# A change to a kernel

A Trainium2 kernel in raw Bass. Each change is traced through the code before it is run; then its result is given, and at the end why.

## The inputs

From the reference program:

~~~python
kernel_name = 'mk_adj_seq_d2_adj_r2_1f9991'
~~~

The reference program's inputs, by name, type and shape:

~~~text
x: float32 [16, 512, 256]
adj: int32 [16, 512, 512]
L0_gnn_Wq: float32 [2, 128, 256]
L0_gnn_bq: float32 [2, 128]
L0_gnn_Wk: float32 [2, 128, 256]
L0_gnn_bk: float32 [2, 128]
L0_gnn_Wc: float32 [2, 256, 256]
L0_gnn_ln_g: float32 [2, 256]
L0_gnn_ln_b: float32 [2, 256]
L1_gnn_Wq: float32 [256, 256]
L1_gnn_bq: float32 [256]
L1_gnn_Wk: float32 [256, 256]
L1_gnn_bk: float32 [256]
L1_gnn_Wv: float32 [256, 256]
L1_gnn_bv: float32 [256]
L1_gnn_Wo: float32 [256, 256]
L1_gnn_bo: float32 [256]
L1_gnn_gamma: float32 [256]
L1_gnn_beta: float32 [256]
~~~

## The kernel

This version passes the check below. Parts that the changes do not touch are left out, as marked.

~~~python
from contextlib import ExitStack
import concourse.bass as bass
from concourse import mybir
P = 128
NB, N, D = 16, 512, 256
F = 128
H, HD = 8, 32
NT = N // P
DC = D // P
LN_EPS = 1e-5
L0_SCALE = float(F) ** -0.5 / 256
L1_SCALE = float(HD) ** -0.5 / 256
MASKED = -1e33
UP = 16.0
NONE_LEFT = 1e28
SUM_FLOOR = 0.5
DMA_HEADS = ()
LOOP_SLOTS = [("H", 1, "i"), ("H", 2, "i"), ("H", 3, "i"), ("L", 0, "i+2"), ("H", 4, "i"), ("H", 5, "i"),
              ("H", 6, "i"), ("H", 7, "i"), ("H", 0, "i+1"), ("L", 1, "i+2")]
LOOPS = NB - 2
LOOP_TILES = len(LOOP_SLOTS) * NT
TAIL_SLOTS = [("H", h, "i") for h in range(1, 8)] + [("H", h, "i+1") for h in range(8)]
AHEAD = 4
SBANKS = 3
LOOP_JOBS = [
# ... lines 26 to 47 left out
    ("QK", (1, 0), "i+2", 1, (30, 30)),
    ("R", None, "i", 1, (30,)),
    ("OG", (2, 0), "i", 1, (31, 32, 33)),
    ("XW", (1, 0), "i+2", 1, (31, 37)),
    ("V", (1, 2), "i+1", 0, (35, 38)),
    ("VS", None, "i+1", 0, (39, 39)),
    ("WO", (2, 1), "i", 0, (36, 36)),
    ("F", None, "i", 0, (37, 38, 39)),
]
PRO_BLOCKS = [
    (3, [("L", 0, 0), ("L", 0, 1)],
     [("SX", None, 0, 0), ("SX", None, 1, 0), ("S", None, 0, 0), ("QK", (0, 1), 0, 0), ("XW", (2, 0), 0, 0)],
     [("D", None, 0, 0, (0,)),
      ("B", (1, 2), 0, 0, (5,)),
      ("M", None, 1, 0, (0,)),
      ("YH", None, 1, 0, (7,)),
      ("AV", (0, 1), 0, 0, (2, 2, 3, 3)),
      ("RS", None, 0, 0, (3,)),
      ("AV", (1, 0), 1, 0, (7, 7, 7, 7)),
      ("QK", (1, 2), 1, 0, (0, 0)),
# ... lines 68 to 98 left out
TAIL_JOBS = [
# ... lines 100 to 115 left out
    ("F", None, "i", 0, (33, 34, 35)),
    ("RE", None, "i+1", 0, (36,)),
    ("R", None, "i+1", 0, (42,)),
    ("OG", (2, 0), "i+1", 0, (43, 45, 46)),
    ("R", None, "i+1", 1, (59,)),
    ("OG", (1, 2), "i+1", 1, (59, 59, 59)),
    ("WO", (1, 2), "i+1", 0, (59, 59)),
]
PRO_TILES = NT * sum(len(slots) for _, slots, _, _ in PRO_BLOCKS)
PARTS = {"AV": 4, "OG": 3, "R": 1, "N": 1, "S": 1, "B": 1, "D": 1, "M": 1, "YH": 1,
         "RS": 1, "SY": 1, "G": 2, "SX": 2, "RE": 1, "F": 3, "VS": 2}
DVE_TILES, LAST_DVE_TILES = (3,), (1, 3)
def graph_attention(nc, x, adj, l0, l1, out):
    fp32, fp16, bf16, i32 = mybir.dt.float32, mybir.dt.float16, mybir.dt.bfloat16, mybir.dt.int32
    ALU, ACT = mybir.AluOpType, mybir.ActivationFunctionType
    x_v = x.rearrange("b (t p) d -> b p t d", p=P)
# ... lines 132 to 134 left out
    with ctx:
        def sb(name, shape, dt=fp32):
            return ctx.enter_context(nc.sbuf_tensor(name, shape, dt))
        def sem(name):
            return ctx.enter_context(nc.semaphore(name))
        wq0 = sb("wq0", [P, 2, 2, DC, F], fp16)
        wk0 = sb("wk0", [P, 2, 2, DC, F], fp16)
        wc0 = sb("wc0", [P, 2, 2, DC, D], fp16)
        wq1 = sb("wq1", [P, 2, DC, D], fp16)
        wk1 = sb("wk1", [P, 2, DC, D], fp16)
        wv1 = sb("wv1", [P, 2, DC, D], fp16)
        wo1 = sb("wo1", [P, DC, D])
        bq0 = sb("bq0", [P, 2])
        bk0 = sb("bk0", [P, 2])
        bq1 = sb("bq1", [P, DC])
        bk1 = sb("bk1", [P, DC])
        gain_up = sb("gain_up", [P, 2, DC])
        gain_c = sb("gain_c", [P, 2, DC])
# ... lines 153 to 175 left out
        stack = sb("stack", [P, H, 2, N], fp16)
        v1 = sb("v1", [P, NT, D])
        v_pairs = sb("v_pairs", [P, 2, NT, (DMA_HEADS[-1] - DMA_HEADS[0] + 1) * HD if DMA_HEADS else HD], fp16)
        pt_h = sb("pt_h", [P, 4, NT, N])
        rb = sb("rb", [P, N])
        ot = sb("ot", [P, 2, N])
        y_f = sb("y_f", [P, NT, D])
        masked_s = sb("masked_s", [P, 4, N])
        probs = sb("probs", [P, 4, N])
        p_pairs = sb("p_pairs", [P, 4, 2, N], fp16)
        nm_l = sb("nm_l", [P, 2, NT])
        nm_h = sb("nm_h", [P, H, NT])
        sum_l = sb("sum_l", [P, 2, NT])
# ... lines 189 to 202 left out
        adj_spare = masks[2][:].rearrange("p t n -> p (t n)").bitcast(i32).rearrange("p (t n) -> p t n", t=2)
        adj_next = stack[:].rearrange("p h a n -> p (h a n)").bitcast(i32)[:, 0:NT * N] \
            .rearrange("p (t n) -> p t n", t=NT)
        raw_flat = pt_h[:].rearrange("p h t n -> p (h t n)")
        raw, at = {}, 0
        for name, width in (("wq0", 2 * DC * F), ("wk0", 2 * DC * F), ("wc0", 2 * DC * D),
                            ("wq1", DC * D), ("wk1", DC * D), ("wv1", DC * D)):
            raw[name] = raw_flat[:, at:at + width]
            at += width
        ps_s = [ctx.enter_context(nc.psum_tensor(f"ps_s{n}", [P, N], fp32)) for n in range(SBANKS)]
        ps_t = [ctx.enter_context(nc.psum_tensor(f"ps_t{n}", [P, NT, P], fp32)) for n in range(2)]
        ps_j = [ctx.enter_context(nc.psum_tensor(f"ps_j{n}", [P, N], fp32)) for n in range(3)]
        bounce = nc.dram_tensor("bounce", [DC, 4, HD, 4, N], fp16).ap()
        weights_in = sem("weights_in")
# ... lines 217 to 225 left out
        done = {j: sem(f"{j}_done") for j in
                ("QK", "AV", "XW", "Q", "K", "V", "O", "RB", "WO")}
# ... lines 228 to 236 left out
        lo_ready = {j: sem(f"{j}_lo_ready") for j in "QK"}
        bounced = [[sem(f"{j}_bounced{c}") for c in range(DC)] for j in "QK"]
        stacked = [sem(f"stacked{c}") for c in range(DC)]
        some_ready, r_l_ready = sem("some_ready"), sem("r_l_ready")
        r_h_ready, r_wide_ready = sem("r_h_ready"), sem("r_wide_ready")
        rb_ready, ot_ready = sem("rb_ready"), sem("ot_ready")
        y_ready = {s: sem(f"y_ready_{s}") for s in "LF"}
        stats_ready = {s: sem(f"stats_ready_{s}") for s in "LF"}
        aggregated = {s: sem(f"aggregated_{s}") for s in "LF"}
        moments_ready = {s: sem(f"moments_ready_{s}") for s in "LF"}
        rstd_ready = {s: sem(f"rstd_ready_{s}") for s in "LF"}
        normed = {s: sem(f"normed_{s}") for s in "LF"}
        gained = {s: sem(f"gained_{s}") for s in "LF"}
# ... lines 250 to 253 left out
        FIRST = 2
# ... lines 255 to 257 left out
        N_BIASES_IN = 3
        N_WEIGHTS_IN = 2 + 2 * 3
        def by_dma(kind, n, b):
            return b >= 2 if kind == "L" else n in DMA_HEADS
        def count(slots, dma):
            return sum(by_dma(*slot) == dma for slot in slots)
        PRO_SLOTS = [slot for _, slots, _, _ in PRO_BLOCKS for slot in slots]
        def slots_before(i):
            return len(PRO_SLOTS) + len(LOOP_SLOTS) * i
        def named(rows, graph_of):
            return [tuple(graph_of.get(v, v) if isinstance(v, str) else v for v in row) for row in rows]
        def graphs(i):
            return {"i": i, "i+1": i + 1, "i+2": i + 2, "i+3": i + 3}
        def before_loop(i, dma):
            return count(PRO_SLOTS, dma) + count(named(LOOP_SLOTS, graphs(0)), dma) * i
        LAST_COPIED = before_loop(LOOPS, False) + count(named(TAIL_SLOTS[:-H], graphs(LOOPS)), False)
        def nth(b, l):
            if isinstance(b, int) and b + l == 1:
                return 2 if l else 1
            return 2 * b + l
        def l_buffer(b, l):
            return 1 if isinstance(b, int) and (b, l) == (1, 0) else l
        def q_and_k(b, l):
            if isinstance(b, int) and (b, l) == (1, 0):
                return xt2[:, 0], xt2[:, 1]
            return qt0[:], kt0[:]
        def by_dve(o, r):
            return r in (LAST_DVE_TILES if isinstance(o, int) and o >= LAST_COPIED else DVE_TILES)
        def copied(o, r):
            mine = [t for t in range(NT) if by_dve(o, t) == by_dve(o, r)]
            before = o * (len(DVE_TILES) if by_dve(o, r) else NT - len(DVE_TILES))
            if isinstance(o, int) and o >= LAST_COPIED:
                more = (o - LAST_COPIED) * (len(LAST_DVE_TILES) - len(DVE_TILES))
                before += more if by_dve(o, r) else -more
            return copied_dve if by_dve(o, r) else copied_act, before + mine.index(r) + 1
        def scores_bank(pos):
            return pos % SBANKS if pos < LOOP_TILES - 1 else 1
        def scores_since(pos):
            return next(d for d in range(1, LOOP_TILES) if scores_bank((pos - d) % LOOP_TILES) == scores_bank(pos))
        def x_tile(b):
            return x2 if isinstance(b, int) and b == 1 else x0
        def x_loaded(b):
            if early(b, 2):
                return (x_in, 16) if b == 0 else (x1_in, 16)
            return x_in, 16 * b
        def adj_tile(b, h):
            if early(b, 2):
                return (adj_t[:], adj_spare)[h] if b == 0 else adj_next[:, 2 * h:2 * h + 2]
            return adj_t[:]
        def adj_loaded(b, h):
            if early(b, 2):
                return (adj_in, 32) if b == 0 else (adj1_in, 32)
            return adj_in, 16 * (2 * b + h - 1)
        def early(number, n):
            return isinstance(number, int) and number < n
        def settle(eng):
            eng.sem_inc(waits_passed, 1)
# ... lines 315 to 325 left out
            def before_loop_body(i):
                if i == 0:
                    return from_prologue
                return block(0, (), (0, 0), jobs=named(LOOP_JOBS, graphs(i - 1))).in_bank
            def body(i):
                g = graphs(i)
                walk(block(slots_before(i), named(LOOP_SLOTS, g), (before_loop(i, False), before_loop(i, True)),
                           jobs=named(LOOP_JOBS, g), last=before_loop_body(i), before=True, after=("H", 1, g["i+1"]),
                           prev=("H", 0, i)))
# ... lines 335 to 355 left out
            def occupy(self, name, banks, b, l, half):
                if banks is None:
                    return ()
                if name == "B":
                    before = sum((self.in_bank.get(bank, ()) for bank in banks), ())
                    self.in_bank.update({bank: ((name, b, l, 0),) for bank in banks})
                    return before
                side = half // 2 if name in ("AV", "OG") else half
                before = self.in_bank.get(banks[side], ())
                self.in_bank[banks[side]] = ((name, b, l, side),)
                return before
            def ordinal(self, s, kind, n, b):
                dma = by_dma(kind, n, b)
                return self.ords[dma] + (-1 if s < 0 else count(self.slots[:s], dma))
# ... lines 370 to 383 left out
            def tiles_at(self, k, ahead):
                first = not self.before and k == 0
                ks = range(0 if first else k + ahead, k + ahead + 1)
                return [t for t in map(self.tile, ks) if t is not None]
            def slot_of(self, kind, n, b):
                for s, (kind_, n_, b_) in enumerate(self.slots):
                    same_graph = b is b_ or (isinstance(b, int) and isinstance(b_, int) and b == b_)
                    if (kind_, n_) == (kind, n) and same_graph:
                        return self.q0 + s
                return self.q0 - 1
            def ordinal_of(self, kind, n, b):
                for s, (kind_, n_, b_) in enumerate(self.slots):
                    same_graph = b is b_ or (isinstance(b, int) and isinstance(b_, int) and b == b_)
                    if (kind_, n_) == (kind, n) and same_graph:
                        return self.ordinal(s, kind, n, b)
                return self.ordinal(-1, kind, n, b)
            def late_jobs(self, k):
                got = list(self.jobs.get(k - 1, ()))
                return got + (list(self.jobs.get(k, ())) if k >= self.n - 1 else [])
        PART_PAIRS = ((0, 0), (0, 1), (1, 0))
        split_weights = [
            [(raw["wq0"][:, l * DC * F:(l + 1) * DC * F], lambda a, l=l: wq0[:, a, l].rearrange("p c f -> p (c f)"), F),
             (raw["wk0"][:, l * DC * F:(l + 1) * DC * F], lambda a, l=l: wk0[:, a, l].rearrange("p c f -> p (c f)"), F),
             (raw["wc0"][:, l * DC * D:(l + 1) * DC * D], lambda a, l=l: wc0[:, a, l].rearrange("p c f -> p (c f)"), D)]
            for l in range(2)]
        split_weights += [[
            (raw["wq1"], lambda a: wq1[:, a].rearrange("p c f -> p (c f)"), D),
            (raw["wk1"], lambda a: wk1[:, a].rearrange("p c f -> p (c f)"), D),
            (raw["wv1"], lambda a: wv1[:, a].rearrange("p c f -> p (c f)"), D),
        ]]
        blk = ctx.enter_context(nc.Block())
        @blk.sync
        def _(sp):
            def load_adj(b, h):
                if not early(b, 2):
                    sp.wait_ge(mask_ready, 2 * b + h)
                    settle(sp)
                sp.dma_start(adj_tile(b, h), adj_v[b][:, 2 * h:2 * h + 2]).then_inc(adj_loaded(b, h)[0], 16)
            def load_raw(name, src, done_in):
                sp.dma_start(raw[name].rearrange("p (c e) -> p c e", c=DC),
                             src.rearrange("(c p) e -> p c e", p=P)).then_inc(done_in, 16)
            def load_layer(l, done_in):
                for name, src, width in (("wq0", l0["Wq"], F), ("wk0", l0["Wk"], F), ("wc0", l0["Wc"], D)):
                    sp.dma_start(raw[name][:, l * DC * width:(l + 1) * DC * width].rearrange("p (c f) -> p c f", c=DC),
                                 src[l].rearrange("(c p) f -> p c f", p=P)).then_inc(done_in, 16)
            def load_x(b):
                if not early(b, 2):
                    sp.wait_ge(y_ready["L"], 2 * nth(0 if early(b, 3) else b - 1, 0) + 2)
                    settle(sp)
                sp.dma_start(x_tile(b)[:], x_v[b]).then_inc(x_loaded(b)[0], 16)
            def turn_x(b, l):
                L = nth(b, l)
# ... lines 436 to 440 left out
                if early(b, 2) and l == 1:
                    sp.wait_ge(done["XW"], 2 * L)
                    settle(sp)
                elif not early(b, 2):
                    sp.wait_ge(done["XW"], 2 * (L - 1))
                    settle(sp)
                if not early(L, 1):
# ... lines 448 to 452 left out
            def turn_x2(b):
                sp.wait_ge(ys_ready, nth(b, 1) + 1)
                settle(sp)
                if not early(b, 1):
                    sp.wait_ge(done["V"], 2 * b)
                    settle(sp)
                    sp.wait_ge(done["K"], DC * b)
                    settle(sp)
                sp.dma_start_transpose(xt2[:].rearrange("p a c (t n) -> p (a c t) n", n=P),
                                       ys[:].rearrange("p a c t k -> p (a c t k)")).then_inc(xt2_in, 16)
            def turn_p(slot, o, rows=range(NT)):
                kind, n, b = slot
                for r in rows:
                    sp.wait_ge(p_ready, NT * o + r + 1)
                    settle(sp)
                    if kind == "L":
                        L = nth(b, n)
# ... lines 470 to 473 left out
                    else:
                        G = 2 * b + n // 4
# ... lines 476 to 481 left out
            def copy_maskh(b, tiles, each, rows=range(NT)):
                for r in rows:
                    sp.wait_ge(masked, tiles + each * (r + 1))
                    settle(sp)
                    sp.wait_ge(mask1_ready, 16 * (b + 1))
                    settle(sp)
                    sp.dma_start(mask_h[:, r], mask_a1[:, r]).then_inc(maskh_ready[r], 16)
# ... lines 489 to 520 left out
            turn_x(1, 0)
            for dst, src in ((bq1, l1["bq"]), (bk1, l1["bk"])):
                sp.dma_start(dst[:], src).then_inc(biases_in, 16)
            sp.dma_start(bv1[:], l1["bv"].partition_broadcast(P)).then_inc(biases_in, 16)
            load_adj(1, 0)
            load_adj(1, 1)
            sp.dma_start(wo1[:], l1["Wo"].rearrange("(c p) e -> p c e", p=P)).then_inc(weights_in, 16)
            sp.dma_start(bo1, l1["bo"].partition_broadcast(P)).then_inc(weights_in, 16)
            for n, (g, s) in enumerate(((l0["g"][0], l0["b"][0]), (l0["g"][1], l0["b"][1]), (l1["g"], l1["b"]))):
                sp.dma_start(gain[:, n], g.partition_broadcast(P)).then_inc(weights_in, 16)
                sp.dma_start(shift[:, n], s.partition_broadcast(P)).then_inc(weights_in, 16)
            turn_x(0, 1)
            load_x(2)
# ... lines 534 to 539 left out
            def heads_by_dma(b, heads, o):
                mine = [n for n in heads if n in DMA_HEADS]
                for k, n in enumerate(mine):
                    turn_p(("H", n, b), o + k)
                return o + len(mine)
# ... lines 545 to 580 left out
        def _(pool):
# ... lines 582 to 587 left out
            def rstd_of(s, c):
                pool.wait_ge(moments_ready[s], c + 1)
                pool.tensor_tensor(rstd[s][:], var_eps[s][:], minus_half[:], ALU.pow).then_inc(rstd_ready[s], 1)
            def split_x(b, half):
                src = x_tile(b)[:].rearrange("p t (c k) -> p c t k", c=DC)
                if half == 0:
                    pool.wait_ge(*x_loaded(b))
                    settle(pool)
                    if not early(b, 1):
                        pool.wait_ge(xt_in, 16 * (nth(b - 1, 0) + 1))
                        settle(pool)
                    pool.tensor_copy(xs[:, 0], src).then_inc(xs_hi, 1)
                elif not early(b, 1):
                    pool.wait_ge(xs_hi, b + 1)
                    pool.tensor_tensor(xs[:, 1], src, xs[:, 0], ALU.subtract).then_inc(xs_ready, 1)
            def low_y(L):
                pool.wait_ge(ys_hi, L + 1)
                settle(pool)
                pool.tensor_tensor(ys[:, 1], y_l[:].rearrange("p t (c k) -> p c t k", c=DC), ys[:, 0], ALU.subtract)\
                    .then_inc(ys_ready, 1)
            def gain_or_shift(b, l, half):
                L = nth(b, l)
                dst = x2 if l else x1
                kept = y_f if early(b, 2) and L == 1 else dst
                if half == 0:
                    if early(L, 1):
                        pool.wait_ge(weights_in, 16 * N_WEIGHTS_IN)
                        pool.tensor_tensor(shift[:, 1], shift[:, 1], bo1, ALU.add).then_inc(bo_added, 1)
                        pool.wait_ge(bo_added, 1)
                    pool.wait_ge(normed["L"], L + 1)
                    settle(pool)
                    if l == 1 and not early(b, 1):
                        pool.wait_ge(xres_ready, b)
                    pool.tensor_tensor(kept[:], y_l[:], gain[:, l:l + 1, :].to_broadcast([P, NT, D]), ALU.mult)\
                        .then_inc(gained["L"], 1)
                else:
                    if early(b, 2) and L == 1:
                        pool.wait_ge(y_ready["L"], 2 * nth(0, 1) + 2)
                        settle(pool)
                    pool.wait_ge(gained["L"], L + 1)
                    pool.tensor_tensor(dst[:], kept[:], shift[:, l:l + 1, :].to_broadcast([P, NT, D]), ALU.add)\
                        .then_inc(ln_done["L"], 1)
            def residual(b):
                pool.wait_ge(ln_done["L"], 2 * NB if isinstance(b, int) and b == NB - 1 else 2 * b + 3)
                settle(pool)
                if not early(b, 1):
                    pool.wait_ge(out_stored, 16 * b)
                    settle(pool)
                pool.tensor_copy(y_f[:], x2[:]).then_inc(xres_ready, 1)
            def finish(b, half):
                if half == 0:
# ... lines 639 to 642 left out
                        last = pool.tensor_scalar(y_f[:, t], y_f[:, t], minus_mean["F"][:, t:t + 1],
                                                  rstd["F"][:, t:t + 1], ALU.add, ALU.mult)
# ... lines 645 to 649 left out
                if half == 2:
# ... lines 651 to 653 left out
                    pool.wait_ge(ln_done["F"], b + 1)
                    pool.dma_start(out_v[b], y_f[:]).then_inc(out_stored, 16)
            def split_v(b, half):
                cols = v1[:, :, DMA_HEADS[0] * HD:(DMA_HEADS[-1] + 1) * HD]
                if half == 0:
                    pool.wait_ge(v_ready, 2 * b + 2)
                    settle(pool)
                    if not early(b, 1):
                        pool.wait_ge(done["O"], 4 * b)
                        settle(pool)
                    pool.tensor_copy(v_pairs[:, 0], cols).then_inc(v_hi, 1)
                else:
                    pool.wait_ge(v_hi, b + 1)
                    pool.tensor_tensor(v_pairs[:, 1], cols, v_pairs[:, 0], ALU.subtract).then_inc(v_pairs_ready, 1)
            def low_tile(q, r, kind, n, b, pos, o, waits):
                pool.wait_ge(p_hi, NT * o + r + 1)
                settle(pool)
                pool.tensor_tensor(p_pairs[:, r, 1], probs[:, r], p_pairs[:, r, 0], ALU.subtract).then_inc(p_ready, 1)
            def job(name, banks, b, l, half, before, blk_):
                if name == "SX" and b < NB:
                    split_x(b, half)
                if name == "RS":
                    rstd_of("L", nth(b, l))
                if name == "SY":
                    low_y(nth(b, l))
                if name == "G":
                    gain_or_shift(b, l, half)
                if name == "RE":
                    residual(b)
                if name == "F":
                    finish(b, half)
                if name == "VS" and DMA_HEADS:
                    split_v(b, half)
            def walk(b_):
                for j in b_.pre:
                    job(*j, b_)
                for k in range(b_.n):
                    for t in b_.tiles_at(k, b_.ahead - 3):
                        if by_dma(*t[2:5]):
                            low_tile(*t)
                    for j in b_.late_jobs(k):
                        job(*j, b_)
# ... lines 696 to 698 left out
        def _(pe):
            def bank(index, occupants):
                for name, b, l, half in occupants:
                    if name == "B":
                        pe.wait_ge(bias_ready, 1)
                    if name == "QK":
                        pe.wait_ge(qk_ready, 2 * nth(b, l) + half + 1)
                    if name == "XW":
                        pe.wait_ge(xw_ready, 2 * nth(b, l) + half + 1)
                    if name == "AV":
                        pe.wait_ge(y_ready["L"], 2 * nth(b, l) + half + 1)
                    if name == "QH":
                        pe.wait_ge(lo_ready["QK"[half]], DC * b + l + 1)
                    if name == "V":
                        pe.wait_ge(v_ready, 2 * b + half + 1)
                    if name == "OG":
                        pe.wait_ge(rb_ready if half else ot_ready, FIRST + 2 * b + l + 1)
                    if name == "WO":
                        pe.wait_ge(y_ready["F"], FIRST + 2 * b + half + 1)
                return ps_j[index]
# ... lines 719 to 737 left out
            def split_product(dst, lhs, rhs, chunks=DC, more=False):
                terms = [(a, c, e) for e in range(chunks) for a, c in PART_PAIRS]
                for n, (a, c, e) in enumerate(terms):
                    last = pe.matmul(dst, lhs(a, e), rhs(c, e), start=n == 0,
                                     stop=n == len(terms) - 1 and not more)
                return last
            def transposes(q, r, kind, n, b, pos, o, waits, before_last):
                pe.wait_ge(exps, NT * q + r + 1)
                if before_last is not None and before_last[2] == "L" and not by_dma(*before_last[2:5]):
                    r_, l, b_ = before_last[1], before_last[3], before_last[4]
                    pe.wait_ge(pt_lo_ready, NT * nth(b_, l) + r_ + 1)
                if not early(NT * o + r, 2):
                    pe.wait_ge(*(copied(o, r - 2) if r >= 2 else copied(o - 1, r + 2)))
                for t in range(NT):
                    last = pe.transpose(ps_t[r % 2][:, t], probs[:, r, t * P:(t + 1) * P], ident[:])
                last.then_inc(transposed, 1)
            def job(name, banks, b, l, half, before, blk_):
                L = nth(b, l)
                if name == "B":
                    wide, sums = (ps_j[bank][:] for bank in banks)
                    def shift_through(n, w, c0, shift_n):
                        for c in range(DC):
                            last = pe.matmul(sums[:, n:n + 1], w(c)[:, c0:c0 + P],
                                             shift_c[:, shift_n, c:c + 1], start=c == 0, stop=c == DC - 1)
                        return last
# ... lines 763 to 827 left out
                if name == "OG":
                    g, r = l, half
                    if r < 2:
# ... lines 831 to 844 left out
                        for t in range(NT):
                            for term, (a, c) in enumerate(PART_PAIRS):
                                for n in heads:
# ... lines 848 to 853 left out
                                    elif term == 0:
                                        last = pe.matmul(dst, v1[:, t, n * HD:(n + 1) * HD], pt_h[:, h, t, at],
                                                         start=t == 0, stop=t == NT - 1)
                        last.then_inc(done["O"], 1)
                    else:
                        pe.wait_ge(r_wide_ready, 2 * b + g + 1)
                        out_bank = bank(banks[1], before)
                        for t in range(NT):
                            last = pe.transpose(out_bank[:, t * P:(t + 1) * P],
                                                r_wide[:, t].rearrange("p h d -> p (h d)"), ident[:])
                        last.then_inc(done["RB"], 1)
                if name == "WO":
                    pe.wait_ge(ot_ready, FIRST + 2 * b + 2)
                    out_bank = bank(banks[half], before)
                    for t in range(2):
                        at = (2 * half + t) * P
                        for g in range(2):
                            last = pe.matmul(out_bank[:, t * D:(t + 1) * D], ot[:, g, at:at + P], wo1[:, g],
                                             start=g == 0, stop=g == 1)
                    last.then_inc(done["WO"], 1)
            def walk(b_):
                for j in b_.pre:
                    job(*j, b_)
                for k in range(b_.n):
                    ahead = b_.tiles_at(k, b_.ahead)
                    if k == 0 and not b_.before:
                        for t in ahead:
                            scores(*t)
                        ahead = []
                    if not by_dma(*b_.tile(k)[2:5]):
                        transposes(*b_.tile(k), b_.tile(k - 2))
                    for t in ahead:
                        scores(*t)
                    for j in b_.jobs.get(k, ()):
                        job(*j, b_)
# ... lines 889 to 893 left out
        def _(act):
            def exp(q, r, kind, n, b, pos, o, waits):
                tile = NT * q + r
                act.wait_ge(masked, tile + 1)
                for dma, o_ in waits:
                    act.wait_ge(p_ready if dma else transposed, NT * o_ + r + 1)
                nm, total = (nm_l, sum_l) if kind == "L" else (nm_h, sum_h)
                n = l_buffer(b, n) if kind == "L" else n
                act.activation(probs[:, r], masked_s[:, r], ACT.Exp, bias=nm[:, n, r:r + 1], scale=-1.0,
                               accum_out=total[:, n, r:r + 1]).then_inc(exps, 1)
            def copy_tile(q, r, kind, n, b, pos, o, waits):
                act.wait_ge(transposed, NT * o + r + 1)
                dst = (pt_l[:, 0] if kind == "L" else pt_h[:, n % 4])[:, :, r * P:(r + 1) * P]
                act.activation(dst, ps_t[r % 2][:], ACT.Copy).then_inc(copied_act, 1)
            def high_tile(q, r, kind, n, b, pos, o, waits):
                act.wait_ge(exps, NT * q + r + 1)
                if not early(o, 1):
                    act.wait_ge(turned[r], 16 * o)
                act.activation(p_pairs[:, r, 0], probs[:, r], ACT.Copy).then_inc(p_hi, 1)
            def ys_free(b, l):
                if l == 0 and early(b, 2):
                    if b == 1:
                        act.wait_ge(xt_in, 16 * (nth(0, 1) + 1))
                elif l == 1 and early(b, 1):
                    act.wait_ge(xt_in, 16 * (nth(1, 1) + 1))
                else:
                    act.wait_ge(xt2_in, 16 * b)
                    if l == 1:
                        act.wait_ge(xt_in, 16 * (nth(b, 1) + 1))
            def job(name, banks, b, l, half, before, blk_):
                L = nth(b, l)
                if name == "S":
                    act.wait_ge(weights0_in, 16 * N_WEIGHTS0_IN)
                    for full, part, _ in split_weights[0]:
                        act.activation(part(0), full, ACT.Copy, scale=UP).then_inc(weights_hi, 1)
                    act.wait_ge(bias0_ready, 1)
                if name == "W" and half == 0:
                    act.wait_ge(scaled, 1)
                    for full, part, width in split_weights[l]:
                        for c in range(DC):
                            at = slice(c * width, (c + 1) * width)
                            act.activation(part(0)[:, at], full[:, at], ACT.Copy, scale=gain_up[:, l - 1, c:c + 1])\
                                .then_inc(weights_hi, 1)
                if name == "YH":
                    act.wait_ge(normed["L"], L + 1)
                    ys_free(b, l)
                    act.activation(ys[:, 0], y_l[:].rearrange("p t (c k) -> p c t k", c=DC), ACT.Copy).then_inc(ys_hi, 1)
                if name == "R":
                    act.wait_ge(r_h_ready, 2 * b + l + 1)
                    act.wait_ge(done["RB"], FIRST + 2 * b + l)
                    act.activation(r_wide.rearrange("p t h d -> p h t d"),
                                   r_h[:].unsqueeze(3).to_broadcast([P, 4, NT, HD]), ACT.Copy)\
                        .then_inc(r_wide_ready, 1)
                if banks is None or name == "B":
                    return
                bank = ps_j[banks[half % 2]][:]
                if name == "QK":
                    act.wait_ge(done["QK"], 2 * L + half + 1)
                    dst, bias = q_and_k(b, l)[half], (bq0, bk0)[half]
                    if early(b, 1) and l == 1:
                        act.wait_ge(bias_ready, 1)
                    act.activation(dst[:, 0], bank, ACT.Identity, bias=bias[:, l:l + 1]).then_inc(qk_hi, 1)
                if name == "XW":
                    act.wait_ge(done["XW"], 2 * L + half + 1)
                    act.activation(xw[:, 0, 2 * half:2 * half + 2].rearrange("p t e -> p (t e)"), bank, ACT.Copy,
                                   scale=1 / UP)\
                        .then_inc(xw_hi, 1)
                if name == "QH":
                    act.wait_ge(done["QK"[half]], DC * b + l + 1)
                    if not early(b, 1):
                        act.wait_ge(bounced[half][l], 16 * b)
# ... lines 965 to 967 left out
                if name == "OG" and half == 2:
                    g = l
                    act.wait_ge(done["RB"], FIRST + 2 * b + g + 1)
                    act.wait_ge(ot_ready, FIRST + 2 * b + g)
                    act.activation(rb[:], ps_j[banks[1]][:], ACT.Copy).then_inc(rb_ready, 1)
            def walk(b_):
                for j in b_.pre:
                    job(*j, b_)
                for k in range(b_.n):
                    for t in b_.tiles_at(k, b_.ahead - 2):
                        exp(*t)
                    for t in b_.tiles_at(k, b_.ahead - 3):
                        if by_dma(*t[2:5]):
                            high_tile(*t)
                    copy_now(b_, k)
                    for j in b_.late_jobs(k):
                        job(*j, b_)
            def copy_now(b_, k):
                t = b_.tile(k)
                if not by_dma(*t[2:5]) and not by_dve(t[6], t[1]):
                    copy_tile(*t)
# ... lines 989 to 991 left out
        def _(dve):
# ... lines 993 to 1007 left out
            def copy_tile(q, r, kind, n, b, pos, o, waits):
                dve.wait_ge(transposed, NT * o + r + 1)
                dst = (pt_l[:, 0] if kind == "L" else pt_h[:, n % 4])[:, :, r * P:(r + 1) * P]
                dve.tensor_copy(dst, ps_t[r % 2][:]).then_inc(copied_dve, 1)
            def low_tile(q, r, kind, n, b, pos, o, waits):
                dve.wait_ge(transposed, NT * o + r + 1)
                dve.wait_ge(*copied(o, r))
                at = slice(r * P, (r + 1) * P)
                dve.tensor_tensor(pt_l[:, 1, :, at], ps_t[r % 2][:], pt_l[:, 0, :, at], ALU.subtract)\
                    .then_inc(pt_lo_ready, 1)
            def statistics(s, c, y, half):
                dve.wait_ge(y_ready[s], (FIRST if s == "F" else 0) + 2 * c + half + 1)
                for t in range(2 * half, 2 * half + 2):
                    last = dve.bn_stats(stats[s][:, t], y[:, t])
                last.then_inc(stats_ready[s], 1)
                if half == 1:
                    dve.wait_ge(stats_ready[s], 2 * c + 2)
                    settle(dve)
                    for t in range(NT):
                        last = dve.bn_aggr(moments[s][:, t], stats[s][:, t])
                    last.then_inc(aggregated[s], 1)
                    dve.wait_ge(aggregated[s], c + 1)
                    dve.tensor_scalar(minus_mean[s][:], moments[s][:, :, 0], -1.0, None, ALU.mult)
                    dve.tensor_scalar(var_eps[s][:], moments[s][:, :, 1], LN_EPS, None, ALU.add)\
                        .then_inc(moments_ready[s], 1)
            def low_weights(n):
                for m, (full, part, width) in enumerate(split_weights[n]):
                    if n == 0:
                        dve.wait_ge(weights_hi, m + 1)
                        last = dve.scalar_tensor_tensor(part(1), full, UP, part(0), ALU.mult, ALU.subtract)
                    else:
                        for c in range(DC):
                            at = slice(c * width, (c + 1) * width)
                            dve.wait_ge(weights_hi, 3 + (3 * (n - 1) + m) * DC + c + 1)
                            last = dve.scalar_tensor_tensor(part(1)[:, at], full[:, at], gain_up[:, n - 1, c:c + 1],
                                                            part(0)[:, at], ALU.mult, ALU.subtract)
                last.then_inc(weights_ready, 1)
            def make_mask(b, h):
                dve.wait_ge(*adj_loaded(b, h))
                settle(dve)
                dve.tensor_scalar(masks[b % 3][:, 2 * h:2 * h + 2], adj_tile(b, h), 0.0, MASKED, ALU.is_equal,
                                  ALU.mult).then_inc(mask_ready, 1)
            def job(name, banks, b, l, half, before, blk_):
                L = nth(b, l)
# ... lines 1052 to 1055 left out
                if name == "S":
                    dve.wait_ge(biases0_in, 16 * N_BIASES0_IN)
                    dve.tensor_scalar(bq0[:, 0:1], bq0[:, 0:1], UP, None, ALU.mult)
                    dve.tensor_scalar(bk0[:, 0:1], bk0[:, 0:1], UP, None, ALU.mult).then_inc(bias0_ready, 1)
                    low_weights(0)
                    make_mask(0, 0)
                    make_mask(0, 1)
                if name == "D":
                    dve.wait_ge(weights1_in, 16 * N_WEIGHTS1_IN)
                    dve.tensor_scalar(gain_up[:], gain_c[:], UP, None, ALU.mult).then_inc(scaled, 1)
                    dve.tensor_copy(shift_wide, shift_c[:].unsqueeze(3).to_broadcast([P, 2, DC, P]))\
                        .then_inc(wide_ready, 1)
                if name == "B":
# ... lines 1069 to 1073 left out
                    dve.tensor_tensor(bq1[:], bq1[:], sums[:, 2:4], ALU.add)
                    dve.tensor_tensor(bk1[:], bk1[:], sums[:, 4:6], ALU.add).then_inc(bias_added, 1)
                    dve.wait_ge(bias_added, 1)
                    for bias in (bq0[:, 1:2], bk0[:, 1:2], bq1[:], bk1[:]):
                        dve.tensor_scalar(bias, bias, UP, None, ALU.mult)
                    dve.tensor_scalar(bx1[:], wide[:, 0:D], UP, None, ALU.mult).then_inc(bx1_hi, 1)
                    dve.wait_ge(bx1_hi, 1)
                    lower = slice(P // 2, P)
                    dve.scalar_tensor_tensor(bx1[lower], wide[lower, 0:D], UP, bx1[lower], ALU.mult, ALU.subtract)
                    dve.tensor_tensor(bv1[:], bv1[:], wide[:, D:2 * D], ALU.add).then_inc(bias_ready, 1)
                if name == "W" and half == 1:
                    dve.wait_ge(scaled, 1)
                    low_weights(l)
                if name == "M":
                    make_mask(b, l)
                if name in ("S", "D", "B", "W", "M", "YH", "RS", "SY", "G", "SX", "RE", "F", "VS"):
                    return
                if name == "N":
                    dve.wait_ge(rstd_ready["L"], L + 1)
                    for t in range(NT):
                        last = dve.tensor_scalar(y_l[:, t], y_l[:, t], minus_mean["L"][:, t:t + 1],
                                                 rstd["L"][:, t:t + 1], ALU.add, ALU.mult)
                    last.then_inc(normed["L"], 1)
                    return
                if name == "R":
                    g = l
                    G = 2 * b + g
                    dve.wait_ge(exps, NT * (blk_.slot_of("H", 4 * g + 3, b) + 1))
                    dve.wait_ge(done["RB"], FIRST + G)
                    dve.reciprocal(r_h[:], sum_h[:, 4 * g:4 * g + 4]).then_inc(r_h_ready, 1)
                    return
# ... lines 1105 to 1107 left out
                if name == "QK":
                    dve.wait_ge(qk_hi, 2 * L + half + 1)
                    dst, bias = q_and_k(b, l)[half], (bq0, bk0)[half]
                    dve.scalar_tensor_tensor(dst[:, 1], bank, bias[:, l:l + 1], dst[:, 0],
                                             ALU.add, ALU.subtract).then_inc(qk_ready, 1)
                if name == "XW":
                    dve.wait_ge(xw_hi, 2 * L + half + 1)
                    dve.scalar_tensor_tensor(xw[:, 1, nts], two, 1 / UP, xw[:, 0, nts], ALU.mult,
                                             ALU.subtract).then_inc(xw_ready, 1)
                if name == "AV" and half % 2 == 1:
                    if half == 1:
                        dve.wait_ge(done["AV"], NT * L + 2)
                        dve.wait_ge(exps, NT * (blk_.slot_of("L", l, b) + 1))
                        dve.tensor_scalar(some_l[:], sum_l[:, l_buffer(b, l)], SUM_FLOOR, None, ALU.max).then_inc(some_ready, 1)
# ... lines 1122 to 1129 left out
                        else:
                            dve.wait_ge(ln_done["L"], nth(b, 0) + 1)
                    dve.wait_ge(done["AV"], NT * L + half + 1)
                    src = x1 if l else x_tile(b)
                    for t in range(2):
                        nt = half - 1 + t
                        last = dve.scalar_tensor_tensor(y_l[:, nt], ps_j[banks[half // 2]][:, t * D:(t + 1) * D],
                                                        r_l[:, nt:nt + 1], src[:, nt], ALU.mult, ALU.add)
                    last.then_inc(y_ready["L"], 1)
                    statistics("L", L, y_l, half // 2)
                if name == "QH":
# ... lines 1141 to 1146 left out
                if name == "V":
                    dve.wait_ge(done["V"], 2 * b + half + 1)
                    if DMA_HEADS and not early(b, 1):
                        dve.wait_ge(v_pairs_ready, b)
# ... lines 1151 to 1153 left out
                if name == "OG" and half == 2:
                    g = l
                    dve.wait_ge(done["O"], 2 * (2 * b + g + 1))
                    dve.wait_ge(rb_ready, FIRST + 2 * b + g + 1)
                    dve.tensor_tensor(ot[:, g], ps_j[banks[0]][:], rb[:], ALU.mult).then_inc(ot_ready, 1)
                if name == "WO":
                    dve.wait_ge(done["WO"], 2 * b + half + 1)
                    dve.wait_ge(xres_ready, b + 1)
                    dve.tensor_tensor(y_f[:, nts], two, y_f[:, nts], ALU.add).then_inc(y_ready["F"], 1)
                    statistics("F", b, y_f, half)
            def walk(b_):
                for j in b_.pre:
                    job(*j, b_)
                for k in range(b_.n):
                    for t in b_.tiles_at(k, b_.ahead - 1):
                        mask(*t)
                    t = b_.tile(k)
                    if not by_dma(*t[2:5]):
                        if by_dve(t[6], t[1]):
                            copy_tile(*t)
                        if t[2] == "L":
                            low_tile(*t)
                    for j in b_.late_jobs(k):
                        job(*j, b_)
            dve.sem_inc(y_ready["F"], FIRST)
            dve.sem_inc(ot_ready, FIRST)
            program(walk)
            dve.wait_ge(weights_in, 16 * N_WEIGHTS_IN)
            dve.wait_ge(moments_ready["F"], NB)
            for t in range(NT):
                dve.scalar_tensor_tensor(y_f[:, t], y_f[:, t], minus_mean["F"][:, t:t + 1], gain[:, 2],
                                         ALU.add, ALU.mult).then_inc(normed["F"], 1)
            dve.wait_ge(rstd_ready["F"], NB)
            for t in range(NT):
                dve.wait_ge(normed["F"], NB - 1 + t + 1)
                dve.scalar_tensor_tensor(y_f[:, t], y_f[:, t], rstd["F"][:, t:t + 1], shift[:, 2],
                                         ALU.mult, ALU.add).then_inc(last_rows, 1)
def kernel(**inputs):
    import numpy as _np
# ... lines 1193 to 1197 left out
    def dram(name, a):
        a = _np.ascontiguousarray(a)
        arrays[name] = a
        return nc.dram_tensor(name, a.shape, _mybir.dt.from_np(a.dtype), kind="ExternalInput").ap()
    def arr(name):
        return _np.asarray(inputs[name])
# ... lines 1204 to 1216 left out
    l1 = {
        "Wq": dram("l1_wq", arr("L1_gnn_Wq")),
        "Wk": dram("l1_wk", arr("L1_gnn_Wk")),
        "Wv": dram("l1_wv", arr("L1_gnn_Wv")),
        "Wo": dram("l1_wo", arr("L1_gnn_Wo")),
        "bq": dram("l1_bq", arr("L1_gnn_bq").reshape(2, 128).T),
# ... lines 1223 to 1228 left out
    out = nc.dram_tensor("out_dram", arrays["x_dram"].shape, _mybir.dt.float32, kind="ExternalOutput").ap()
# ... lines 1230 to 1233 left out
~~~

## The check

Each version is built for the chip and then run in the instruction-level simulator with its race detector on. The run must end, and the outputs must be finite and agree with the reference within bounds. A version can fail by a data race, a semaphore race, a deadlock, NaN or inf, wrong values, a read of memory that it has not written, or a refusal by the build. The simulator fills memory that was never written with NaN and refuses most reads of bytes that still belong to an earlier tile. The race detector takes semaphore waits and drains, with what follows from them, as order. Queue order serves between TensorE's matmuls and transposes, except in the row-tile case below; on another engine it does not order a compute instruction's write after an earlier compute instruction's read, whatever the distance. It also counts as data races, when nothing orders them, two engines on one PSUM bank and 32-partition quadrant, reads included; two matmuls from different row tiles of one tiling mode into one bank and quadrant; and two Pool instructions in which different Q7 cores both read or both write the same 16 partitions, the cores being counted from each operand's start partition. A wait on an engine's compute instruction covers its earlier compute instructions. Most reads of SBUF or PSUM bytes last written under another tensor's name are refused, padding included.

## Change 1, to the kernel above

~~~diff
--- before.py
+++ after.py
@@ -51,13 +51,18 @@
     ("XW", (1, 0), "i+2", 1, (31, 37)),
     ("V", (1, 2), "i+1", 0, (35, 38)),
     ("VS", None, "i+1", 0, (39, 39)),
-    ("WO", (2, 1), "i", 0, (36, 36)),
+    ("WO", (2, 1), "i", 0, (38, 38)),
     ("F", None, "i", 0, (37, 38, 39)),
+    ("OH", None, "i", 0, (15,)),
+    ("OL", None, "i", 0, (15,)),
+    ("OH", None, "i", 1, (33,)),
+    ("OL", None, "i", 1, (33,)),
 ]
 PRO_BLOCKS = [
     (3, [("L", 0, 0), ("L", 0, 1)],
      [("SX", None, 0, 0), ("SX", None, 1, 0), ("S", None, 0, 0), ("QK", (0, 1), 0, 0), ("XW", (2, 0), 0, 0)],
      [("D", None, 0, 0, (0,)),
+      ("W", None, 0, 3, (7, 7)),
       ("B", (1, 2), 0, 0, (5,)),
       ("M", None, 1, 0, (0,)),
       ("YH", None, 1, 0, (7,)),
@@ -119,10 +124,18 @@
     ("OG", (2, 0), "i+1", 0, (43, 45, 46)),
     ("R", None, "i+1", 1, (59,)),
     ("OG", (1, 2), "i+1", 1, (59, 59, 59)),
+    ("OH", None, "i", 0, (15,)),
+    ("OL", None, "i", 0, (15,)),
+    ("OH", None, "i", 1, (29,)),
+    ("OL", None, "i", 1, (29,)),
+    ("OH", None, "i+1", 0, (47,)),
+    ("OL", None, "i+1", 0, (47,)),
+    ("OH", None, "i+1", 1, (51,)),
+    ("OL", None, "i+1", 1, (51,)),
     ("WO", (1, 2), "i+1", 0, (59, 59)),
 ]
 PRO_TILES = NT * sum(len(slots) for _, slots, _, _ in PRO_BLOCKS)
-PARTS = {"AV": 4, "OG": 3, "R": 1, "N": 1, "S": 1, "B": 1, "D": 1, "M": 1, "YH": 1,
+PARTS = {"AV": 4, "OG": 3, "R": 1, "N": 1, "S": 1, "B": 1, "D": 1, "OH": 1, "OL": 1, "M": 1, "YH": 1,
          "RS": 1, "SY": 1, "G": 2, "SX": 2, "RE": 1, "F": 3, "VS": 2}
 DVE_TILES, LAST_DVE_TILES = (3,), (1, 3)
 def graph_attention(nc, x, adj, l0, l1, out):
@@ -143,7 +156,7 @@
         wq1 = sb("wq1", [P, 2, DC, D], fp16)
         wk1 = sb("wk1", [P, 2, DC, D], fp16)
         wv1 = sb("wv1", [P, 2, DC, D], fp16)
-        wo1 = sb("wo1", [P, DC, D])
+        wo1 = sb("wo1", [P, 2, DC, D], fp16)
         bq0 = sb("bq0", [P, 2])
         bk0 = sb("bk0", [P, 2])
         bq1 = sb("bq1", [P, DC])
@@ -179,6 +192,7 @@
         pt_h = sb("pt_h", [P, 4, NT, N])
         rb = sb("rb", [P, N])
         ot = sb("ot", [P, 2, N])
+        ot_pairs = sb("ot_pairs", [P, 2, 2, N], fp16)
         y_f = sb("y_f", [P, NT, D])
         masked_s = sb("masked_s", [P, 4, N])
         probs = sb("probs", [P, 4, N])
@@ -206,7 +220,7 @@
         raw_flat = pt_h[:].rearrange("p h t n -> p (h t n)")
         raw, at = {}, 0
         for name, width in (("wq0", 2 * DC * F), ("wk0", 2 * DC * F), ("wc0", 2 * DC * D),
-                            ("wq1", DC * D), ("wk1", DC * D), ("wv1", DC * D)):
+                            ("wq1", DC * D), ("wk1", DC * D), ("wv1", DC * D), ("wo1", DC * D)):
             raw[name] = raw_flat[:, at:at + width]
             at += width
         ps_s = [ctx.enter_context(nc.psum_tensor(f"ps_s{n}", [P, N], fp32)) for n in range(SBANKS)]
@@ -240,6 +254,8 @@
         some_ready, r_l_ready = sem("some_ready"), sem("r_l_ready")
         r_h_ready, r_wide_ready = sem("r_h_ready"), sem("r_wide_ready")
         rb_ready, ot_ready = sem("rb_ready"), sem("ot_ready")
+        ot_hi, ot_lo = sem("ot_hi"), sem("ot_lo")
+        wo_hi, wo_ready = sem("wo_hi"), sem("wo_ready")
         y_ready = {s: sem(f"y_ready_{s}") for s in "LF"}
         stats_ready = {s: sem(f"stats_ready_{s}") for s in "LF"}
         aggregated = {s: sem(f"aggregated_{s}") for s in "LF"}
@@ -411,6 +427,7 @@
             (raw["wk1"], lambda a: wk1[:, a].rearrange("p c f -> p (c f)"), D),
             (raw["wv1"], lambda a: wv1[:, a].rearrange("p c f -> p (c f)"), D),
         ]]
+        split_weights += [[(raw["wo1"], lambda a: wo1[:, a].rearrange("p c f -> p (c f)"), D)]]
         blk = ctx.enter_context(nc.Block())
         @blk.sync
         def _(sp):
@@ -524,7 +541,7 @@
             sp.dma_start(bv1[:], l1["bv"].partition_broadcast(P)).then_inc(biases_in, 16)
             load_adj(1, 0)
             load_adj(1, 1)
-            sp.dma_start(wo1[:], l1["Wo"].rearrange("(c p) e -> p c e", p=P)).then_inc(weights_in, 16)
+            load_raw("wo1", l1["Wo"], weights_in)
             sp.dma_start(bo1, l1["bo"].partition_broadcast(P)).then_inc(weights_in, 16)
             for n, (g, s) in enumerate(((l0["g"][0], l0["b"][0]), (l0["g"][1], l0["b"][1]), (l1["g"], l1["b"]))):
                 sp.dma_start(gain[:, n], g.partition_broadcast(P)).then_inc(weights_in, 16)
@@ -627,6 +644,10 @@
                     pool.wait_ge(gained["L"], L + 1)
                     pool.tensor_tensor(dst[:], kept[:], shift[:, l:l + 1, :].to_broadcast([P, NT, D]), ALU.add)\
                         .then_inc(ln_done["L"], 1)
+            def low_ot(b, g):
+                pool.wait_ge(ot_hi, 2 * b + g + 1)
+                settle(pool)
+                pool.tensor_tensor(ot_pairs[:, 1, g], ot[:, g], ot_pairs[:, 0, g], ALU.subtract).then_inc(ot_lo, 1)
             def residual(b):
                 pool.wait_ge(ln_done["L"], 2 * NB if isinstance(b, int) and b == NB - 1 else 2 * b + 3)
                 settle(pool)
@@ -678,6 +699,8 @@
                     low_y(nth(b, l))
                 if name == "G":
                     gain_or_shift(b, l, half)
+                if name == "OL":
+                    low_ot(b, l)
                 if name == "RE":
                     residual(b)
                 if name == "F":
@@ -863,13 +886,14 @@
                                                 r_wide[:, t].rearrange("p h d -> p (h d)"), ident[:])
                         last.then_inc(done["RB"], 1)
                 if name == "WO":
-                    pe.wait_ge(ot_ready, FIRST + 2 * b + 2)
+                    if early(b, 1) and half == 0:
+                        pe.wait_ge(wo_ready, 1)
+                    pe.wait_ge(ot_lo, 2 * b + 2)
                     out_bank = bank(banks[half], before)
                     for t in range(2):
                         at = (2 * half + t) * P
-                        for g in range(2):
-                            last = pe.matmul(out_bank[:, t * D:(t + 1) * D], ot[:, g, at:at + P], wo1[:, g],
-                                             start=g == 0, stop=g == 1)
+                        last = split_product(out_bank[:, t * D:(t + 1) * D], lambda a, g: ot_pairs[:, a, g, at:at + P],
+                                             lambda a, g: wo1[:, a, g])
                     last.then_inc(done["WO"], 1)
             def walk(b_):
                 for j in b_.pre:
@@ -927,13 +951,22 @@
                     for full, part, _ in split_weights[0]:
                         act.activation(part(0), full, ACT.Copy, scale=UP).then_inc(weights_hi, 1)
                     act.wait_ge(bias0_ready, 1)
-                if name == "W" and half == 0:
+                if name == "W" and half == 0 and l == 3:
+                    act.wait_ge(weights_in, 16 * N_WEIGHTS_IN)
+                    (full, part, _), = split_weights[3]
+                    act.activation(part(0), full, ACT.Copy, scale=UP).then_inc(wo_hi, 1)
+                elif name == "W" and half == 0:
                     act.wait_ge(scaled, 1)
                     for full, part, width in split_weights[l]:
                         for c in range(DC):
                             at = slice(c * width, (c + 1) * width)
                             act.activation(part(0)[:, at], full[:, at], ACT.Copy, scale=gain_up[:, l - 1, c:c + 1])\
                                 .then_inc(weights_hi, 1)
+                if name == "OH":
+                    act.wait_ge(ot_ready, FIRST + 2 * b + l + 1)
+                    if not early(b, 1):
+                        act.wait_ge(done["WO"], 2 * b)
+                    act.activation(ot_pairs[:, 0, l], ot[:, l], ACT.Copy).then_inc(ot_hi, 1)
                 if name == "YH":
                     act.wait_ge(normed["L"], L + 1)
                     ys_free(b, l)
@@ -941,6 +974,8 @@
                 if name == "R":
                     act.wait_ge(r_h_ready, 2 * b + l + 1)
                     act.wait_ge(done["RB"], FIRST + 2 * b + l)
+                    if l == 0 and not early(b, 1):
+                        act.wait_ge(ot_lo, 2 * b)
                     act.activation(r_wide.rearrange("p t h d -> p h t d"),
                                    r_h[:].unsqueeze(3).to_broadcast([P, 4, NT, HD]), ACT.Copy)\
                         .then_inc(r_wide_ready, 1)
@@ -1081,12 +1116,16 @@
                     lower = slice(P // 2, P)
                     dve.scalar_tensor_tensor(bx1[lower], wide[lower, 0:D], UP, bx1[lower], ALU.mult, ALU.subtract)
                     dve.tensor_tensor(bv1[:], bv1[:], wide[:, D:2 * D], ALU.add).then_inc(bias_ready, 1)
-                if name == "W" and half == 1:
+                if name == "W" and half == 1 and l == 3:
+                    (full, part, _), = split_weights[3]
+                    dve.wait_ge(wo_hi, 1)
+                    dve.scalar_tensor_tensor(part(1), full, UP, part(0), ALU.mult, ALU.subtract).then_inc(wo_ready, 1)
+                elif name == "W" and half == 1:
                     dve.wait_ge(scaled, 1)
                     low_weights(l)
                 if name == "M":
                     make_mask(b, l)
-                if name in ("S", "D", "B", "W", "M", "YH", "RS", "SY", "G", "SX", "RE", "F", "VS"):
+                if name in ("S", "D", "B", "W", "M", "YH", "RS", "SY", "G", "SX", "RE", "F", "VS", "OH", "OL"):
                     return
                 if name == "N":
                     dve.wait_ge(rstd_ready["L"], L + 1)
@@ -1159,7 +1198,7 @@
                 if name == "WO":
                     dve.wait_ge(done["WO"], 2 * b + half + 1)
                     dve.wait_ge(xres_ready, b + 1)
-                    dve.tensor_tensor(y_f[:, nts], two, y_f[:, nts], ALU.add).then_inc(y_ready["F"], 1)
+                    dve.scalar_tensor_tensor(y_f[:, nts], two, 1 / UP, y_f[:, nts], ALU.mult, ALU.add).then_inc(y_ready["F"], 1)
                     statistics("F", b, y_f, half)
             def walk(b_):
                 for j in b_.pre:
~~~

### Trace

Step 1. Hunks, in order.
- LOOP_JOBS: WO "i" moves from 36 to 38. OH/OL "i" are added at 15 (g 0) and 33 (g 1).
- PRO_BLOCKS: `("W", None, 0, 3, (7, 7))`.
- TAIL_JOBS: OH/OL "i" at 15 and 29, "i+1" at 47 and 51.
- PARTS: OH and OL have one part each.
- `wo1` becomes an fp16 pair; `ot_pairs` is new; raw["wo1"] is added in `pt_h`.
- Semaphores ot_hi, ot_lo, wo_hi, wo_ready; split_weights[3].
- SP loads Wo into raw with weights_in.
- Pool: low_ot. PE: WO through split_product. ACT: W 3, OH, a wait in R. DVE: W 3, early return for OH/OL, WO scaled by 1/UP.

Step 2. Raw space. Widths 512+512+1024+512+512+512 = 3584, so wo1 takes fp32 elements 3584 to 4095 of 8192. That is `pt_h` head index 1, t = 3. The access is inside the tensor. Its first overwriter would be an H tile with n % 4 == 1, and block 0 holds only L slots, so the W 3 job of block 0 reads it earlier on ACT and DVE. Aliases in the left-out lines are not shown.

Step 3. Does ACT hang at W 3? It needs weights_in >= 16*8 = 128. The eight DMAs are issued after turn_x(1, 0) and before turn_x(0, 1). load_adj(1, h) has no wait because early(1, 2) holds. The x split for graph 1 is in the `pre` list. No printed line makes SP wait on work after tile 7. The wait is for the full total of that semaphore, so partial DMA counts cannot satisfy it. DVE then waits wo_hi >= 1, which carries the load's completion as well.

Step 4. Operands. The ACT Copy with scale UP writes fp16 in SBUF. The DVE subtraction reads fp32 raw and fp16 part(0). Pool reads `ot` and `ot_pairs`, both SBUF, so the Trainium skill's rule that GpSimd has no PSUM access is kept. PE multiplies fp16 by fp16. Wo is scaled by 16, and DVE multiplies by 1/UP: values agree.

Step 5. Loop, WO at 38. At 38 the jobs that take a bank are, in list order, V half 1 (bank 2), WO half 0 (bank 2), WO half 1 (bank 1). WO half 0 must wait for v_ready 2b+2. DVE evacuates V at its late_jobs(39), before which it runs mask(42); PE issues scores(42) at k = 38 before its jobs. That closes. Pool's F half 0 comes in late_jobs(38), after low_tile of tile 39, and waits for DVE's WO. DVE and PE reach WO without anything of Pool past that point in the printed lines.

Step 6. Reuse of `ot` and `ot_pairs`. OH of graph b waits done["WO"] >= 2b before overwriting the high parts. low_ot follows ot_hi, hence the same wait. DVE overwrites ot for b after rb_ready, which follows R on ACT, where ot_lo >= 2b is waited. ACT's own OH reads precede that rb copy. Ordered.

Step 7. Loop positions. OG g = 1 is at (31, 32, 33), its half 2 at 33, and OH/OL g = 1 at 33 stand later in the list. On ACT, rb for b is copied, then OH waits ot_ready >= FIRST+2b+2, which DVE gives from that rb. This works if same-k jobs keep list order. The g = 0 OG row is left out.

Step 8. Tail positions. TAIL_SLOTS has 7 + 8 = 15 slots, 60 tiles, k = 0..59. Graphs are i = 14 and i+1 = 15. For graph 15, g = 0: `("OG", (2, 0), "i+1", 0, (43, 45, 46))` has half 2 at 46, OH at 47: fine.

Step 9. Graph 15, g = 1. The rows are `("OG", (1, 2), "i+1", 1, (59, 59, 59))` and `("OH", None, "i+1", 1, (51,))`. Is the OH met before the OG on ACT? ACT's walk runs `for j in b_.late_jobs(k)`, which takes jobs.get(k - 1): OH runs at k = 52, and OG half 2 at k = 59, through `if k >= self.n - 1`. So OH comes seven tile steps earlier.

Step 10. The numbers. OH waits `ot_ready, FIRST + 2 * b + l + 1` = 2 + 30 + 1 + 1 = 34. ot_ready starts with FIRST = 2 and gains one for each OG half 2. After graph 15, g = 0, it has 2 + 31 = 33. The 34th increment is DVE's `ot[:, g]` multiply of graph 15, g = 1, which waits `rb_ready, FIRST + 2 * b + g + 1` = 34. That increment of rb_ready is ACT's copy in OG half 2, behind the blocked OH in the same ACT stream. No other printed line increments either semaphore.

Step 11. A second closing of the same cycle: R for g = 1 on DVE needs exps up to `NT * (slot_of("H", 7, 15) + 1)`, the exps of tiles 56 to 59. ACT at k = 52 has issued exp only to tile 54, so those exps are also behind OH. PE then starves on exps, and Pool's OL at 51 waits ot_hi = 32, which never comes.

Step 12. Could the order of jobs rescue this? The positions are keys of `jobs`, and 51 precedes 59 whatever the list order. The cycle is independent of timing. The builder emits raw waits, so the halt would show in the simulator.

Step 13. Weighing. The prologue split, the loop's WO at 38 and buffer reuse close on printed lines, with some aliases and tail rows left out. The tail cycle ACT OH -> DVE OG -> ACT rb is certain on every schedule. The forecast is a deadlock at graph 15's second head group.

Verdict before the run: it deadlocks (chance of passing: 4 in 100).

### Result

The version deadlocked.

~~~text
DeadlockException: Deadlock detected!
simulate(): machine quiescent with 6 timeline(s) still parked — deadlock:
  Core 0: DVE waits for PE, PE waits for ACT, ACT waits for DVE.
  Core 0: DVE is stuck at I-22952 (TensorCopy, kernel.py:1046): transposed (Sem125) is 523 and must be >= 524. PE I-13805 (Matmult, kernel.py:775) would add 1, but comes 4 instructions after I-13801, where PE is stuck; 4 more instructions would add to it.
  Core 0: PE is stuck at I-13801 (EventSemaphore, just before kernel.py:775): exps (Sem116) is 635 and must be >= 636. ACT I-17812 (Activation, kernel.py:926) would add 1, but comes 3 instructions after I-17808, where ACT is stuck; 4 more instructions would add to it.
  Core 0: ACT is stuck at I-17808 (EventSemaphore, just before kernel.py:969): ot_ready (Sem174) is 33 and must be >= 34. DVE I-22966 (TensorTensor, kernel.py:1197) would add 1, but comes 9 instructions after I-22952, where DVE is stuck.
  Core 0: PL is stuck at I-3040 (EventSemaphore, just before kernel.py:650): ot_hi (Sem175) is 31 and must be >= 32. ACT I-17809 (Activation, kernel.py:969) would add 1, but comes 1 instruction after I-17808, where ACT is stuck.
  Core 0: SP is stuck at I-1859 (DMACopy, kernel.py:595): last_rows (Sem197) is 0 and must be >= 1. DVE I-22996 (TensorScalarPtr, kernel.py:1228) would add 1, but comes 31 instructions after I-22952, where DVE is stuck; 3 more instructions would add to it.
~~~

## Trying a fix

Steps 9 and 10 found it: ACT's `OH` for graph 15, g = 1, put at 51, needs `ot_ready` 34 while it is 33. Both rows must follow `OG` half 2, so 59, between `OG` and `WO`, is the place.

~~~diff
--- before.py
+++ after.py
@@ -131,6 +131,6 @@
     ("OH", None, "i+1", 0, (47,)),
     ("OL", None, "i+1", 0, (47,)),
-    ("OH", None, "i+1", 1, (51,)),
-    ("OL", None, "i+1", 1, (51,)),
+    ("OH", None, "i+1", 1, (59,)),
+    ("OL", None, "i+1", 1, (59,)),
     ("WO", (1, 2), "i+1", 0, (59, 59)),
 ]
~~~

At 59 the list order is `R`, `OG`, `OH`, `OL`, `WO`, so ACT issues the last exps and the `rb` copy before it waits for 34. Pool then brings `ot_lo` to 32, which PE's `WO` needs. No count or space changes. The remaining risk is that the left-out job builder does not keep list order within one position, or that a race or error in the values was hidden; the existing `OG` and `WO` rows at 59 already rely on that order. Chance of passing: 88 in 100.

The patched version passed the check.

The run confirms that the check passes with both rows at 59; the patched version was not run on a chip. The patch cures the fault and gives up no part of the change. "Both rows must follow" is shown for `OH` only: no run left `OL` at 51 alone, where by the printed lines it would hold up Pool. The forecast named the left-out job builder as a risk. The tail's other `OH` and `OL` rows needed no mending.

## Why change 1 failed

The deciding rule comes from the code: each engine meets its waits in stream order, and these waits form a cycle. Before the change the consumer of `ot` was PE's `WO`, listed at 59 after `OG`, and ACT had no wait for this product ahead of its last exps. A chip would hang too: the Trainium skill's page on debugging hangs names unsatisfiable semaphore waits as a cause.

The trace in hindsight. The forecast of a deadlock was right. Steps 9 and 10 decided it. Step 11 found that the missing `exps` starve PE, as the message prints, but it took DVE's link from R's wait on `exps`, while the message has DVE at a tile copy that waits for `transposed`. Step 10's loop through `rb_ready` is also real, but DVE stops earlier. The patched version settles the doubts on the prologue split, the loop's WO at 38 and the reuse of `ot` as far as the check goes. Steps 2, 3 and 7 leaned on left-out aliases, SP lines and the OG row for group 0.

To carry over. When a consumer job is added to a hand-written position table, compare its position with its producer's last part in every table, the tail included. Then check whether the waiting engine's later instructions feed that producer.
